# A change to a kernel

A Trainium2 kernel in raw Bass. Each change is traced through the code before it is run; then its result is given, and at the end why.

## The inputs

From the reference program:

~~~python
kernel_name = 'mk_pixart_seq_d4_seqx_r8_69a87d'
~~~

The reference program's inputs, by name, type and shape:

~~~text
x: float32 [4, 256, 128]
cond_1024: float32 [4, 128]
ctx_1024: float32 [4, 256, 128]
L0_xcond_ln_gamma: float32 [128]
L0_xcond_ln_beta: float32 [128]
L0_xcond_Wq: float32 [128, 128]
L0_xcond_Wk: float32 [128, 128]
L0_xcond_Wv: float32 [128, 128]
L0_xcond_router_W: float32 [384, 3]
L0_xcond_router_b: float32 [3]
L0_xcond_e_w1: float32 [3, 384, 256]
L0_xcond_e_b1: float32 [3, 256]
L0_xcond_e_w2: float32 [3, 256, 128]
L0_xcond_e_b2: float32 [3, 128]
L0_xcond_gate_w1: float32 [384, 128]
L0_xcond_gate_b1: float32 [128]
L0_xcond_gate_w2: float32 [128, 128]
L0_xcond_gate_b2: float32 [128]
L0_xcond_out_w: float32 [128, 128]
L0_xcond_out_b: float32 [128]
L1_xcond_Wq: float32 [128, 128]
L1_xcond_bq: float32 [128]
L1_xcond_Wkv: float32 [128, 256]
L1_xcond_bkv: float32 [256]
L1_xcond_Wp: float32 [128, 128]
L1_xcond_bp: float32 [128]
L1_xcond_Wss_q: float32 [128, 256]
L1_xcond_bss_q: float32 [256]
L1_xcond_Wss_kv: float32 [128, 256]
L1_xcond_bss_kv: float32 [256]
L2_xcond_ada_w: float32 [128, 768]
L2_xcond_ada_b: float32 [768]
L2_xcond_qkv_w: float32 [128, 384]
L2_xcond_qkv_b: float32 [384]
L2_xcond_self_o_w: float32 [128, 128]
L2_xcond_self_o_b: float32 [128]
L2_xcond_norm2_g: float32 [128]
L2_xcond_norm2_b: float32 [128]
L2_xcond_q_w: float32 [128, 128]
L2_xcond_q_b: float32 [128]
L2_xcond_kv_w: float32 [128, 256]
L2_xcond_kv_b: float32 [256]
L2_xcond_cross_o_w: float32 [128, 128]
L2_xcond_cross_o_b: float32 [128]
L2_xcond_mlp_w1: float32 [128, 512]
L2_xcond_mlp_b1: float32 [512]
L2_xcond_mlp_w2: float32 [512, 128]
L2_xcond_mlp_b2: float32 [128]
L3_xcond_w_ada: float32 [128, 1152]
L3_xcond_b_ada: float32 [1152]
L3_xcond_w_qkv: float32 [128, 384]
L3_xcond_b_qkv: float32 [384]
L3_xcond_w_so: float32 [128, 128]
L3_xcond_b_so: float32 [128]
L3_xcond_w_q: float32 [128, 128]
L3_xcond_b_q: float32 [128]
L3_xcond_w_kv: float32 [128, 256]
L3_xcond_b_kv: float32 [256]
L3_xcond_w_co: float32 [128, 128]
L3_xcond_b_co: float32 [128]
L3_xcond_w_m1: float32 [128, 1024]
L3_xcond_b_m1: float32 [1024]
L3_xcond_w_m2: float32 [512, 128]
L3_xcond_b_m2: float32 [128]
~~~

## The kernel

This version passes the check below. Parts that the changes do not touch are left out, as marked.

~~~python
from contextlib import ExitStack
import concourse.bass as bass
from concourse import mybir
F32 = mybir.dt.float32
BF16 = mybir.dt.bfloat16
ALU = mybir.AluOpType
ACT = mybir.ActivationFunctionType
AX_X = mybir.AxisListType.X
B, T, C = 4, 256, 128
NT = T // 128
SLOTS = 2
H, D = 16, 8
HP = H // 2
E3, HID0 = 3, 256
HID = 512
WIN, SHIFT = 64, 32
PARTS = 3
BLOCKS = 6
ROWS = BLOCKS * D
ROWSM = ROWS + 2
TURN_LAG = 1
VW = 32
PT_UNITS = 4
# ... lines 24 to 28 left out
MATS = {
# ... lines 30 to 48 left out
COLS = ["ln_g", "ln_b"] + [f"mod{i}" for i in range(14)] + [f"anchor{i}" for i in range(7)]
# ... lines 50 to 52 left out
ROWV = ["router", "e0", "e1", "e2", "g2", "out"] + [f"{x}{a}" for a in range(5) for x in ("bv", "bo")]
# ... lines 54 to 58 left out
LN_L0, LN_Q, LN_KV, LN_2A, LN_2C, LN_2M, LN_3A, LN_3C, LN_3M = range(9)
EPS = [1e-5, 1e-5, 1e-5, 1e-6, 1e-6, 1e-6, 1e-6, 1e-6, 1e-6]
UPDATES_BEFORE = [0, 1, 0, 2, 3, 4, 5, 6, 7]
A_L1, A_2S, A_2C, A_3W, A_3C = range(5)
NORMS_FOR = [LN_KV, LN_2A, LN_2C, LN_3A, LN_3C]
def sequence_steps():
    def norm(*ns):
        return [(1.0, ("stats", n)) for n in ns] + [(0.8, ("apply", n)) for n in ns] + [(1.0, ("turn", n)) for n in ns]
    def attention(a):
        steps = [(3.5, ("qkv", a)), (3.0, ("stack_write", a)), (3.5, ("stack_read", a))]
        if a == A_3C:
            for j in range(HP + TURN_LAG + 1):
                if j < HP:
                    steps += [(2.5, ("top", j)), (2.5, ("rest", j))]
                if TURN_LAG <= j < HP + TURN_LAG:
                    steps.append((0.5, ("topT", j - TURN_LAG)))
                if j >= TURN_LAG + 1:
                    steps.append((0.5, ("values", a, j - TURN_LAG - 1)))
        elif a == A_3W:
            steps += [(1.8, ("windows", u)) for u in range(2)]
            steps += [(1.0, ("maxT", a)), (2.5, ("max_rows", a))]
            steps += [(1.8, ("windows_T", u)) for u in range(2)]
            steps += [(2.0, ("window_values", h)) for h in range(2)]
        else:
            steps += [(1.2, ("scores", a, j)) for j in range(HP)]
            steps += [(1.0, ("maxT", a)), (2.5, ("max_rows", a))]
            for j in range(HP + 1):
                if j < HP:
                    steps.append((0.5, ("scores_T", a, j)))
# ... lines 88 to 95 stand in the diff
    steps += norm(LN_2A) + attention(A_2S)
    steps += norm(LN_2C) + attention(A_2C)
# ... lines 98 to 104 stand in the diff
    for s in range(SLOTS):
        at = s * SLOT_LAG
        for n, (takes, step) in enumerate(sequence_steps()):
            timed.append((at, s, n, step))
            at += takes
    return [(s, *step) for _, s, _, step in sorted(timed, key=lambda e: e[:3])]
def psum_plan(order):
    big, small = [], []
    for s, kind, *args in order:
        key = (s, kind, *args)
        if kind in ("gates", "l0_hidden", "l0_experts", "scores", "scores_T", "windows", "windows_T", "top", "topT", "out_natural",
                    "gelu", "swiglu", "swiglu_up"):
            big.append(key)
        elif kind in ("mods", "turn", "l0_scores", "l0_probs_turn", "l0_evidence", "l0_router", "l0_routed_turn", "maxT",
                      "out_turn", "project", "mlp2", "mlp3"):
            small.append(key)
        elif kind in ("l0_qkv", "qkv"):
# ... lines 122 to 126 left out
class Ring:
    def __init__(self, keys, size):
        self.size = size
        self.use = {k: n for n, k in enumerate(keys)}
        assert len(self.use) == len(keys)
# ... lines 132 to 135 left out
def chain_kernel(nc: bass.Bass, ins, out):
# ... lines 137 to 139 left out
    top_unit = {key: n for n, key in enumerate(top_order)}
    big_ring, small_ring = Ring(big_keys, NBIG), Ring(small_keys, NSMALL)
    with ExitStack() as ctx:
        def sb(name, shape, dt=F32):
            return ctx.enter_context(nc.sbuf_tensor(name, shape, dt))
        def sem(name):
            return ctx.enter_context(nc.semaphore(name))
        def per_slot_sb(name, shape, dt=F32):
            return [sb(f"{name}{s}", shape, dt) for s in range(SLOTS)]
        W = sb("weights", [128, MAT_COLS])
        cols = sb("cols", [128, len(COLS)])
        ident = sb("ident", [128, 128])
# ... lines 152 to 158 stand in the diff
        cx = per_slot_sb("cx", [128, NT, C])
        cT = per_slot_sb("cT", [128, T])
        cond = per_slot_sb("cond", [128, 1])
        tc_ = per_slot_sb("tanh_cond", [128, 1])
# ... lines 163 to 165 left out
        mod = per_slot_sb("mod", [128, 21])
        half_anchor = per_slot_sb("half_anchor", [128, 7])
        gates = per_slot_sb("gates", [128, 5, C])
        stats = per_slot_sb("stats", [128, 2, NT, 6])
        mv = per_slot_sb("mv", [128, 2, NT, 2])
        ve = per_slot_sb("ve", [128, 2, NT])
# ... lines 172 to 175 left out
        parts = per_slot_sb("parts", [128, PARTS, 2, T], BF16)
        resid = per_slot_sb("resid", [128, 2, T])
        Qs = per_slot_sb("Qs", [128, HP, T], BF16)
        Ks = per_slot_sb("Ks", [128, HP, T], BF16)
        V = per_slot_sb("V", [128, NT * H, VW])
        rowmax = per_slot_sb("rowmax", [128, NT, 2, HP])
        negmax = per_slot_sb("negmax", [16, 2, T], BF16)
        PT = per_slot_sb("PT", [128, 2 * PT_UNITS + 2, NT, T])
# ... lines 184 to 191 left out
        qk0 = resid
        on = [resid[s][:, 0, :].rearrange("p (t c) -> p t c", t=NT) for s in range(SLOTS)]
        hid = [PT[s][:, 0:4, :, :].rearrange("p a b t -> p (a b) t") for s in range(SLOTS)]
        th = [PT[s][:, 4:8, :, :].rearrange("p a b t -> p (a b) t") for s in range(SLOTS)]
# ... lines 196 to 204 stand in the diff
        e_all = sb("e_all", [128, 2, 4, T])
        e_rest = sb("e_rest", [128, 2, 4, T])
        ptop = sb("ptop", [128, CHOSEN_BUFS, 4, T])
        BIG = [ctx.enter_context(nc.psum_tensor(f"big{e}", [128, 2, 512], F32)) for e in range(NBIG)]
        SMALL = [ctx.enter_context(nc.psum_tensor(f"small{e}", [128, 512], F32)) for e in range(NSMALL)]
        OUT = [ctx.enter_context(nc.psum_tensor(f"out{s}", [128, 512], F32)) for s in range(SLOTS)]
        scratch = [nc.dram_tensor(f"parts_scratch{s}", (2, BLOCKS, 128, T), BF16, kind="Internal").ap()
                   for s in range(SLOTS)]
        big_full = [sem(f"big_full{e}") for e in range(NBIG)]
# ... lines 214 to 227 stand in the diff
            softmax0_step=4, router_step=4, router_exp=1, tanh0_done=2, silu0_step=2, routed_step=2,
            x_updated=8, out_full=10, out_free=10,
            part1_done=5, part2_done=5, parts_done=5, scratch_written=5 * 96, stacked=5 * 64,
            negmax_step=4, maxrow_loaded=4 * 64, rden_done=5, tanh3_done=1, swiglu_step=1,
        )
        S = {n: [sem(f"{n}{s}") for s in range(SLOTS)] for n in PER_SEQ}
# ... lines 234 to 240 stand in the diff
            return W[:, at + lo:at + (width if n is None else lo + n)]
        def col(name, n=1):
            return cols[:, COL[name]:COL[name] + n]
        def row(name):
            return rows3[:, ROW[name]:ROW[name] + 1, :].to_broadcast([3, NT, C])
        def of(name, s, it, k):
            assert 0 < k <= PER_SEQ[name], (name, k)
            return S[name][s], it * PER_SEQ[name] + k
# ... lines 249 to 263 left out
        def small_taken(it, key):
            f, v = small_is_free(it, key)
            return f, v + 1
        def tiles(it, free=(), taken=()):
# ... lines 268 to 288 left out
        def follow(it, steps):
            for s, kind, *args in order:
                if kind in steps:
# ... lines 292 to 303 stand in the diff
                sp.dma_start(cx[s][:, :, :], ins["ctx"][bass.ds(b, 1)].rearrange("b (t p) c -> p (b t) c", p=128)).then_inc(S["loaded"][s], 16)
            def stack_write(s, it, a):
                wr = S["scratch_written"][s]
                q_scr = scratch[s][0].rearrange("r c t -> c r t")
                k_scr = scratch[s][1].rearrange("r c t -> c r t")
                sp.wait_ge(*of("part1_done", s, it, a + 1))
                sp.dma_start(q_scr[:, 0:3], parts[s][:, 0:1, 0, :].to_broadcast([128, 3, T])).then_inc(wr, 16)
                sp.dma_start(k_scr[:, 5:6], parts[s][:, 0:1, 1, :]).then_inc(wr, 16)
                sp.wait_ge(*of("parts_done", s, it, a + 1))
                sp.dma_start(k_scr[:, 0:3], parts[s][:, 0:3, 1, :]).then_inc(wr, 16)
                sp.dma_start(k_scr[:, 3:5], parts[s][:, 0:2, 1, :]).then_inc(wr, 16)
                sp.dma_start(q_scr[:, 3:5], parts[s][:, 1:2, 0, :].to_broadcast([128, 2, T])).then_inc(wr, 16)
                sp.dma_start(q_scr[:, 5:6], parts[s][:, 2:3, 0, :]).then_inc(wr, 16)
            def stack_read(s, it, a):
                sp.wait_ge(*of("scratch_written", s, it, 96 * (a + 1)))
                for i, stacked in enumerate((Qs[s], Ks[s])):
                    for p in range(2):
                        src = scratch[s][i].rearrange("r (d p h) t -> p (r d) (h t)", p=2, d=D)[p]
                        dst = stacked[64 * p:64 * p + ROWS].rearrange("r h t -> r (h t)")
                        sp.dma_start(dst, src).then_inc(S["stacked"][s], 16)
            def max_rows(s, it, a):
                sp.wait_ge(*small_taken(it, (s, "maxT", a)))
                for part in range(2):
                    for p in range(2):
                        r = 64 * p + ROWS + part
                        sp.dma_start(Qs[s][r:r + 1, :, :], negmax[s][HP * p:HP * p + HP, part, :]).then_inc(S["maxrow_loaded"][s], 16)
            def store(s, it):
# ... lines 331 to 343 stand in the diff
                for t in tiles(it, free=[key], taken=taken):
                    pe.wait_ge(*t)
                for t in range(NT):
                    mm = pe.transpose(small(key)[:, t * 128:(t + 1) * 128], src(t), ident[:, :])
                mm.then_inc(small_ready(key), 1)
            def bias_rows(dst, name, ones, start=True):
                return pe.matmul(dst, ones[:, :], row(name), start=start, stop=False, skip_group_check=True)
            def natural(key, it, terms, name, ones=None, taken=()):
                for t in tiles(it, free=[key], taken=taken):
                    pe.wait_ge(*t)
                dst = small(key)
                bias_rows(nat(dst), name, ones3 if ones is None else ones)
                for t in range(NT):
                    for i, (a, m) in enumerate(terms):
                        mm = pe.matmul(dst[:, t * 128:(t + 1) * 128], a[:, t * 128:(t + 1) * 128], m, start=False,
                                       stop=(i == len(terms) - 1), skip_group_check=True)
# ... lines 360 to 365 stand in the diff
                    pe.matmul(small(key)[:, i:i + 1], w("mod", i * C, C), silu[s][:, :], start=True, stop=True)
                for i in range(7):
                    m = w(f"l0_w1_{i // 2}_2", (i % 2) * C, C) if i < 6 else w("l0_g1_2")
                    mm = pe.matmul(small(key)[:, 14 + i:15 + i], m, cond[s][:, :], start=True, stop=True)
# ... lines 370 to 375 stand in the diff
                    dst = big(key)[:, bank, 0:n * C]
                    pe.matmul(dst, ones3[:, :], rows3[:, ROW["gate0"] + lo:ROW["gate0"] + lo + n, :], start=True, stop=False, skip_group_check=True)
                    mm = pe.matmul(dst, siluB[s][:, :], w("gate", lo * C, n * C), start=False, stop=True, skip_group_check=True)
                mm.then_inc(big_ready(key), 1)
            def norm_turn(s, it, n):
# ... lines 381 to 386 stand in the diff
                pe.matmul(small(key)[:, 0:T], w("l0_q"), hT[s][:, :], start=True, stop=True)
                pe.matmul(small(key)[:, T:2 * T], w("l0_k"), cT[s][:, :], start=True, stop=True).then_inc(small_ready(key), 1)
                key = (s, "v")
# ... lines 390 to 393 left out
            def l0_scores(s, it):
                key = (s, "l0_scores")
                for t in tiles(it, free=[key], taken=[(s, "l0_qkv")]):
# ... lines 397 to 400 left out
            def l0_probs_turn(s, it):
                key = (s, "l0_probs_turn")
                pe.wait_ge(*of("softmax0_step", s, it, 4))
                pe.wait_ge(*small_is_free(it, key))
                for k in range(NT):
                    for t in range(NT):
                        mm = pe.transpose(small(key)[:, k * T + t * 128:k * T + (t + 1) * 128], p0[s][:, t, k * 128:(k + 1) * 128], ident[:, :])
                mm.then_inc(small_ready(key), 1)
            def l0_evidence(s, it):
# ... lines 410 to 415 left out
            def l0_router(s, it):
                key = (s, "l0_router")
                for t in tiles(it, free=[key], taken=[(s, "l0_evidence")]):
                    pe.wait_ge(*t)
                rw = w("l0_router")
                for t in range(NT):
                    dst = small(key)[:, 4 * t:4 * t + E3]
# ... lines 423 to 428 left out
            def l0_hidden(s, it, half):
                key = (s, "l0_hidden", half)
                pe.wait_ge(*big_is_free(it, key))
                for i in range(4 * half, min(4 * half + 4, 7)):
                    n = i - 4 * half
                    dst = big(key)[:, n // 2, (n % 2) * T:(n % 2 + 1) * T]
                    for j, act in enumerate((hT[s], kvT[s])):
                        m = w(f"l0_w1_{i // 2}_{j}", (i % 2) * C, C) if i < 6 else w(f"l0_g1_{j}")
                        mm = pe.matmul(dst, m, act[:, :], start=(j == 0), stop=(j == 1))
                mm.then_inc(big_ready(key), 1)
            def l0_experts(s, it):
# ... lines 440 to 442 left out
                for t in range(NT):
                    pe.matmul(big(key)[:, t, 0:E3 * C], twos3[:, :], rows3[:, ROW["e0"]:ROW["e0"] + E3, :], start=True, stop=False, skip_group_check=True)
# ... lines 445 to 450 left out
                pe.wait_ge(*big_taken(it, (s, "l0_experts")))
                turn((s, "l0_routed_turn"), s, lambda t: upd[s][:, t, :], it)
            def l0_out(s, it):
# ... lines 454 to 459 stand in the diff
                for t in tiles(it, free=[key], taken=norms):
                    pe.wait_ge(*t)
                pe.matmul(small(key)[:, 0:T], w(f"q{a}"), hT[s][:, :], start=True, stop=True)
                pe.matmul(small(key)[:, T:2 * T], w(f"k{a}"), kv[:, :], start=True, stop=True).then_inc(small_ready(key), 1)
                natural((s, "v", a), it, [(kv, w(f"v{a}"))], f"bv{a}")
            def scores(s, it, a, j):
# ... lines 466 to 469 left out
                for t in range(NT):
                    for p in range(2):
                        r = slice(64 * p, 64 * p + ROWS)
                        mm = pe.matmul(big(key)[:, p, t * T:(t + 1) * T], Qs[s][r, j, t * 128:(t + 1) * 128], Ks[s][r, j, :], start=True, stop=True)
# ... lines 474 to 484 left out
            def window_scores(s, it, key, turned):
# ... lines 486 to 489 left out
                pe.sem_inc(passed["pe"], 1)
                for i in range(4):
                    for wdw in range(T // WIN):
                        for p in range(2):
# ... lines 494 to 497 left out
                            dst = big(key)[64 * (wdw % 2):64 * (wdw % 2) + 64, p, c0:c0 + WIN]
# ... lines 499 to 526 left out
            def window_values(s, it, half):
# ... lines 528 to 532 left out
                pe.sem_inc(passed["pe"], 1)
# ... lines 534 to 552 left out
            def top_turn(s, it, j):
                key, g = (s, "topT", j), top_unit[s, j]
                pe.wait_ge(p_done, it * (SLOTS * HP) + g + 1)
# ... lines 556 to 575 left out
            def hidden(s, it, key, n, mat, lo):
                pe.wait_ge(*small_taken(it, (s, "turn", n)))
# ... lines 578 to 583 left out
            def swiglu_gate(s, it):
                hidden(s, it, (s, "swiglu"), LN_3M, "l3_w1", 0)
            def swiglu_up(s, it):
                hidden(s, it, (s, "swiglu_up"), LN_3M, "l3_w1", HID)
            def mlp_out(s, it, key, done, mat, name, ones):
                pe.wait_ge(*big_taken(it, done))
                natural(key, it, [(hid[s][:, i, :], w(mat, i * C, C)) for i in range(4)], name, ones)
            def mlp2(s, it):
                mlp_out(s, it, (s, "mlp2"), (s, "gelu"), "l2_w2", "l2_b2", ones3)
# ... lines 593 to 602 stand in the diff
                    l0_evidence=l0_evidence, l0_router=l0_router, l0_hidden=l0_hidden, l0_experts=l0_experts,
                    l0_routed_turn=l0_routed_turn, l0_out=l0_out, qkv=qkv, scores=scores, maxT=max_turn, scores_T=scores_T,
                    values=values, windows=windows, windows_T=windows_T, window_values=window_values, top=top, topT=top_turn,
                    out_natural=out_natural, out_turn=out_turn, project=project, gelu=gelu_hidden, mlp2=mlp2,
                    swiglu=swiglu_gate, swiglu_up=swiglu_up, mlp3=mlp3))
        @block.scalar
        def _(act):
            def tanh_cond(s, it):
                act.wait_ge(*of("loaded", s, it, 64))
                nc.scalar.activation(tc_[s][:, :], cond[s][:, :], ACT.Tanh, scale=0.5).then_inc(S["tanh_cond"][s], 1)
            def gates_out(s, it):
                key = (s, "gates")
                act.wait_ge(*big_filled(it, key))
                nc.scalar.copy(gates[s][:, 0:2, :].rearrange("p g c -> p (g c)"), big(key)[:, 0, 0:2 * C])
                nc.scalar.copy(gates[s][:, 2:5, :].rearrange("p g c -> p (g c)"), big(key)[:, 1, 0:3 * C]).then_inc(big_freed(key), 1)
            def take(s, it, key, dst, src):
                act.wait_ge(*small_filled(it, key))
                nc.scalar.copy(dst, src).then_inc(small_freed(key), 1)
            def norm_out(s, it, n):
                key = (s, "turn", n)
                if n == LN_L0:
# ... lines 624 to 630 left out
                dst, src = (kvT if n == LN_KV else hT)[s], small(key)
                if n == LN_3A:
                    nc.scalar.activation(dst[:, 0:T - SHIFT], src[:, SHIFT:T], ACT.Identity, scale=sc, bias=sh)
                    nc.scalar.activation(dst[:, T - SHIFT:T], src[:, 0:SHIFT], ACT.Identity, scale=sc, bias=sh).then_inc(small_freed(key), 1)
                else:
                    nc.scalar.activation(dst[:, :], src[:, 0:T], ACT.Identity, scale=sc, bias=sh).then_inc(small_freed(key), 1)
# ... lines 637 to 643 left out
            def l0_router_exp(s, it):
                act.wait_ge(*small_taken(it, (s, "l0_router")))
# ... lines 646 to 660 left out
            def first_parts(s, it, a):
# ... lines 662 to 664 left out
                nc.scalar.activation(parts[s][:, 0, 1, :], small(key)[:, T:2 * T], ACT.Identity, bias=col(f"bk{a}")).then_inc(S["part1_done"][s], 1)
# ... lines 666 to 684 left out
            def window_half_out(s, it, half):
                act.wait_ge(*of("out_full", s, it, 2 * A_3W + half + 1))
                dst = OT[s][:, :, :].rearrange("p g (t w q) -> p (g t) w q", t=NT, w=2)[:, :, half, :]
                nc.scalar.copy(dst, OUT[s][:, :].rearrange("p (g q) -> p g q", q=WIN)).then_inc(S["out_free"][s], 1)
# ... lines 689 to 696 left out
            def top_exp(s, it, j):
                key, g = (s, "top", j), top_unit[s, j]
                act.wait_ge(top_step, it * (SLOTS * HP * 4) + 4 * g + 2)
                if g >= 2:
                    act.wait_ge(p_done, it * (SLOTS * HP) + g - 1)
# ... lines 702 to 705 left out
            def rest_exp(s, it, j):
                g = top_unit[s, j]
                act.wait_ge(top_step, it * (SLOTS * HP * 4) + 4 * g + 4)
# ... lines 709 to 712 left out
            def chosen_out(s, it, j):
                key, c = (s, "topT", j), 2 * (j % PT_UNITS)
                act.wait_ge(*big_filled(it, key))
                nc.scalar.copy(PT[s][:, c:c + 2].rearrange("p a b t -> p a (b t)"), big(key)[:, :, :]).then_inc(big_freed(key), 1)
# ... lines 717 to 730 left out
            def l0_values_out(s, it):
                key = (s, "l0_qkv")
# ... lines 733 to 735 left out
            def l0_probs_out(s, it):
                key = (s, "l0_probs_turn")
                take(s, it, key, p0T[s][:, :, :].rearrange("p k t -> p (k t)"), small(key)[:, :])
            def l0_evidence_out(s, it):
                key = (s, "l0_evidence")
# ... lines 741 to 743 left out
                take(s, it, key, oT[s][:, :], small(key)[:, 0:T])
            for g in MATS:
                lo = GROUP_AT[g]
# ... lines 747 to 753 stand in the diff
                    l0_evidence=l0_evidence_out, l0_router=l0_router_exp, l0_hidden=l0_tanh, l0_routed_turn=l0_routed_out,
                    l0_out=l0_gate_tanh, qkv=first_parts, scores_T=probabilities, windows_T=window_probabilities,
                    values=half_out, window_values=window_half_out, top=top_exp, rest=rest_exp, topT=chosen_out,
                    out_turn=output_out, gelu=gelu, swiglu=swiglu_tanh))
        @block.vector
        def _(dve):
            def cond_silu(s, it):
                dve.wait_ge(*of("tanh_cond", s, it, 1))
                nc.vector.scalar_tensor_tensor(out=silu[s][:, :], in0=tc_[s][:, :], scalar=1.0, in1=cond[s][:, :],
                                               op0=ALU.add, op1=ALU.mult).then_inc(S["silu_step"][s], 1)
                dve.wait_ge(*of("silu_step", s, it, 1))
                nc.vector.tensor_scalar(silu[s][:, :], silu[s][:, :], 0.5, None, ALU.mult).then_inc(S["silu_step"][s], 1)
                nc.vector.tensor_copy(condB[s][:, :], cond[s][:, 0:1].to_broadcast([128, 128])).then_inc(S["silu_step"][s], 1)
                dve.wait_ge(*of("silu_step", s, it, 2))
                nc.vector.tensor_copy(siluB[s][:, :], silu[s][:, 0:1].to_broadcast([128, 128])).then_inc(S["silu_step"][s], 1)
            def mods_out(s, it):
                key = (s, "mods")
                dve.wait_ge(*small_filled(it, key))
                nc.vector.tensor_tensor(mod[s][:, :], small(key)[:, 0:21], col("mod0", 21), ALU.add).then_inc(small_freed(key), 1)
                dve.wait_ge(*small_taken(it, key))
                nc.vector.tensor_scalar(mod[s][:, 0:7], mod[s][:, 0:7], 1.0, None, ALU.add).then_inc(S["mod_step"][s], 1)
                nc.vector.tensor_scalar(half_anchor[s][:, :], mod[s][:, 14:21], 0.5, None, ALU.mult).then_inc(S["mod_step"][s], 1)
            def norm_stats(s, it, n):
                src = cx if n == LN_KV else x
                if n == LN_L0:
                    dve.wait_ge(*of("loaded", s, it, 64))
                elif n != LN_KV:
                    dve.wait_ge(*of("x_updated", s, it, UPDATES_BEFORE[n]))
                for t in range(NT):
                    last = nc.vector.bn_stats(stats[s][:, n % 2, t, :], src[s][:, t, :])
                last.then_inc(S["bn_done"][s], 1)
                dve.wait_ge(*of("bn_done", s, it, n + 1))
                dve.sem_inc(passed["dve"], 1)
# ... lines 787 to 792 stand in the diff
                for t in range(NT):
                    last = nc.vector.tensor_scalar(xn[s][:, n % 2, t, :], src[s][:, t, :], mv[s][:, n % 2, t, 0:1],
                                                   rstd[s][:, n % 2, t:t + 1], ALU.subtract, ALU.mult)
                last.then_inc(S["xn_done"][s], 1)
            def l0_max(s, it):
                key = (s, "l0_scores")
# ... lines 799 to 802 left out
                nc.vector.tensor_scalar(nm0[s][:, :], m0[s][:, :], -SCALE0, None, ALU.mult).then_inc(S["softmax0_step"][s], 1)
            def l0_normalise(s, it):
                dve.wait_ge(*small_taken(it, (s, "l0_scores")))
                nc.vector.reciprocal(m0[s][:, :], z0[s][:, :]).then_inc(S["softmax0_step"][s], 1)
                dve.wait_ge(*of("softmax0_step", s, it, 3))
                for t in range(NT):
                    last = nc.vector.tensor_scalar(p0[s][:, t, :], p0[s][:, t, :], m0[s][:, t:t + 1], None, ALU.mult)
# ... lines 810 to 818 left out
            def l0_router_norm(s, it):
                dve.wait_ge(*of("router_exp", s, it, 1))
                nc.vector.tensor_reduce(rm[s][:, :], rl[s][:, :, :], AX_X, ALU.add).then_inc(S["router_step"][s], 1)
# ... lines 822 to 824 left out
                nc.vector.scalar_tensor_tensor(out=rl[s][:, :, :], in0=rl[s][:, :, :], scalar=0.5,
                                               in1=rm[s][:, :].unsqueeze(2).to_broadcast([128, NT, E3]),
                                               op0=ALU.mult, op1=ALU.mult).then_inc(S["router_step"][s], 1)
            def l0_silu(s, it, half):
# ... lines 829 to 831 left out
                nc.vector.tensor_scalar(th[s][:, lo:hi, :], th[s][:, lo:hi, :], 1.0, None, ALU.add).then_inc(S["silu0_step"][s], 1)
# ... lines 833 to 853 left out
            def l0_update(s, it):
                key = (s, "l0_out")
                dve.wait_ge(*small_taken(it, (s, "l0_gate")))
                dve.wait_ge(*small_filled(it, key))
                nc.vector.scalar_tensor_tensor(out=upd[s][:, :, :], in0=th[s][:, 7, :].rearrange("p (t c) -> p t c", t=NT), scalar=1.0,
                                               in1=nat(small(key)), op0=ALU.add, op1=ALU.mult).then_inc(small_freed(key), 1)
                dve.wait_ge(*small_taken(it, key))
                nc.vector.scalar_tensor_tensor(out=x[s][:, :, :], in0=upd[s][:, :, :], scalar=0.5, in1=x[s][:, :, :],
                                               op0=ALU.mult, op1=ALU.add).then_inc(S["x_updated"][s], 1)
            def update(s, it, key, gate=None, factor=1.0):
                dve.wait_ge(*small_filled(it, key))
                if gate is None:
                    nc.vector.tensor_tensor(upd[s][:, :, :], nat(small(key)), x[s][:, :, :], ALU.add).then_inc(small_freed(key), 1)
                    dve.wait_ge(*small_taken(it, key))
                    nc.vector.tensor_copy(x[s][:, :, :], upd[s][:, :, :]).then_inc(S["x_updated"][s], 1)
                else:
                    g = GATE[gate]
                    nc.vector.scalar_tensor_tensor(out=upd[s][:, :, :], in0=nat(small(key)), scalar=factor,
                                                   in1=gates[s][:, g:g + 1, :].to_broadcast([128, NT, C]),
                                                   op0=ALU.mult, op1=ALU.mult).then_inc(small_freed(key), 1)
                    dve.wait_ge(*small_taken(it, key))
                    nc.vector.tensor_tensor(x[s][:, :, :], upd[s][:, :, :], x[s][:, :, :], ALU.add).then_inc(S["x_updated"][s], 1)
            def residues(s, it, a):
                key = (s, "qkv", a)
                dve.wait_ge(*of("part1_done", s, it, a + 1))
                for i, b in enumerate((f"bq{a}", f"bk{a}")):
# ... lines 880 to 885 stand in the diff
                for p in range(2):
                    last = nc.vector.tensor_reduce(rowmax[s][:, :, p, 4 * u:4 * u + 4],
                                                   big(key)[:, p, :].rearrange("q (w i k) -> q w i k", w=NT, k=WIN), AX_X, ALU.max)
# ... lines 889 to 895 left out
            def minus_maxima(s, it, a):
                key = (s, "maxT", a)
                dve.wait_ge(*small_filled(it, key))
                nc.vector.tensor_scalar(negmax[s][:, 0, :], small(key)[0:16, 0:T], -1.0, None, ALU.mult).then_inc(S["negmax_step"][s], 1)
                dve.wait_ge(*of("negmax_step", s, it, a + 1))
                nc.vector.scalar_tensor_tensor(out=negmax[s][:, 1, :], in0=small(key)[0:16, 0:T], scalar=-1.0, in1=negmax[s][:, 0, :],
                                               op0=ALU.mult, op1=ALU.subtract).then_inc(small_freed(key), 1)
            def normalise(s, it, a):
                key = (s, "out_natural", a)
                dve.wait_ge(*big_filled(it, key))
                o = big(key)[:, :, :].rearrange("p t (h d) -> p t h d", d=VW)
                den = rden[s][:, :].rearrange("p (t h) -> p t h", t=NT)
                nc.vector.reciprocal(den, o[:, :, :, D]).then_inc(S["rden_done"][s], 1)
# ... lines 909 to 913 left out
            def top_16(s, it, j):
# ... lines 915 to 919 left out
                dve.sem_inc(passed["dve"], 1)
# ... lines 921 to 923 left out
                if g >= 2:
                    dve.wait_ge(e_done, it * (SLOTS * HP) + g - 1)
# ... lines 926 to 931 left out
                dve.sem_inc(passed["dve"], 1)
# ... lines 933 to 936 left out
                dve.sem_inc(passed["dve"], 1)
# ... lines 938 to 940 left out
            def swiglu(s, it):
                ka = (s, "swiglu")
                dve.wait_ge(*of("tanh3_done", s, it, 1))
                nc.vector.tensor_scalar(th[s][:, 0:4, :], th[s][:, 0:4, :], 1.0, None, ALU.add).then_inc(S["swiglu_step"][s], 1)
                dve.wait_ge(*of("swiglu_step", s, it, 1))
                for i in range(4):
                    last = nc.vector.scalar_tensor_tensor(out=hid[s][:, i, :], in0=big(ka)[:, i // 2, (i % 2) * T:(i % 2 + 1) * T],
                                                          scalar=col(f"l3_b1_{i}"), in1=th[s][:, i, :], op0=ALU.add, op1=ALU.mult)
                last.then_inc(big_freed(ka), 1)
            def swiglu_up(s, it):
                ka, kb = (s, "swiglu"), (s, "swiglu_up")
                for t in [big_taken(it, ka), big_filled(it, kb)]:
                    dve.wait_ge(*t)
                for i in range(4):
                    last = nc.vector.scalar_tensor_tensor(out=hid[s][:, i, :], in0=big(kb)[:, i // 2, (i % 2) * T:(i % 2 + 1) * T],
                                                          scalar=col(f"l3_b1_{4 + i}"), in1=hid[s][:, i, :], op0=ALU.add, op1=ALU.mult)
                last.then_inc(big_freed(kb), 1)
            def project_out(s, it, a):
                update(s, it, (s, "project", a), {A_2S: "l2a", A_3W: "l3a", A_3C: "l3c"}.get(a))
            def mlp2_out(s, it):
                update(s, it, (s, "mlp2"), "l2m")
            def mlp3_out(s, it):
                update(s, it, (s, "mlp3"), "l3m", 0.5)
            both = range(SLOTS)
            for f in big_free + small_free:
# ... lines 966 to 992 stand in the diff
                    l0_router=l0_router_max, l0_router_norm=l0_router_norm, l0_hidden=l0_silu, l0_experts=l0_route,
                    l0_out=l0_update, qkv=residues, scores=maxima, windows=window_maxima, maxT=minus_maxima, top=top_16,
                    out_natural=normalise, project=project_out, mlp2=mlp2_out, swiglu=swiglu, swiglu_up=swiglu_up, mlp3=mlp3_out))
# ... lines 996 to 1013 stand in the diff
                if g >= CHOSEN_BUFS:
                    t, i = top_order[g - CHOSEN_BUFS]
# ... lines 1016 to 1025 stand in the diff
    from concourse.bass_utils import run_bass_kernel_spmd
    a = {k: np.asarray(v) for k, v in inputs.items()}
    l0, l1, l2, l3 = ({k[len(p):]: v for k, v in a.items() if k.startswith(p)} for p in
                      ("L0_xcond_", "L1_xcond_", "L2_xcond_", "L3_xcond_"))
    turn = [(2 * h2 + p) * D + d for d in range(D) for p in range(2) for h2 in range(HP)]
# ... lines 1031 to 1033 left out
    qkvo = [
        (l1["Wq"], l1["bq"], thirds(l1["Wkv"], 0), thirds(l1["bkv"], 0), thirds(l1["Wkv"], 1), thirds(l1["bkv"], 1), l1["Wp"], l1["bp"]),
        (*(f(l2[n], i) for i in (0, 1, 2) for f, n in ((thirds, "qkv_w"), (thirds, "qkv_b"))), l2["self_o_w"], l2["self_o_b"]),
        (l2["q_w"], l2["q_b"], thirds(l2["kv_w"], 0), thirds(l2["kv_b"], 0), thirds(l2["kv_w"], 1), thirds(l2["kv_b"], 1), l2["cross_o_w"], l2["cross_o_b"]),
        (*(f(l3[n], i) for i in (0, 1, 2) for f, n in ((thirds, "w_qkv"), (thirds, "b_qkv"))), l3["w_so"], l3["b_so"]),
        (l3["w_q"], l3["b_q"], thirds(l3["w_kv"], 0), thirds(l3["b_kv"], 0), thirds(l3["w_kv"], 1), thirds(l3["b_kv"], 1), l3["w_co"], l3["b_co"]),
    ]
    q_ss, kv_ss, ada2, ada3 = (l1["Wss_q"], l1["bss_q"]), (l1["Wss_kv"], l1["bss_kv"]), (l2["ada_w"], l2["ada_b"]), (l3["w_ada"], l3["b_ada"])
    scales = [(*q_ss, 0), (*kv_ss, 0), (*ada2, 1), (*ada2, 4), (*ada3, 1), (*ada3, 4), (*ada3, 7)]
    shifts = [(*q_ss, 1), (*kv_ss, 1), (*ada2, 0), (*ada2, 3), (*ada3, 0), (*ada3, 3), (*ada3, 6)]
    gates = [(*ada2, 2), (*ada2, 5), (*ada3, 2), (*ada3, 5), (*ada3, 8)]
    def by_rows(m):
        return np.concatenate([m[i * C:(i + 1) * C] for i in range(m.shape[0] // C)], axis=1)
    mats = {"l0_q": l0["Wq"], "l0_k": l0["Wk"], "l0_v": l0["Wv"], "l0_router": by_rows(l0["router_W"]), "l0_g2": l0["gate_w2"], "l0_out": l0["out_w"],
            "mod": np.concatenate([thirds(m, i) for m, _, i in scales + shifts], axis=1),
            "gate": np.concatenate([thirds(m, i) for m, _, i in gates], axis=1),
            "l2_w1": l2["mlp_w1"], "l2_w2": by_rows(l2["mlp_w2"]), "l3_w1": l3["w_m1"], "l3_w2": by_rows(l3["w_m2"])}
    vecs = {"ln_g": l0["ln_gamma"], "ln_b": l0["ln_beta"], "n2_g": l2["norm2_g"], "n2_b": l2["norm2_b"], "anchor6": l0["gate_b1"]}
    rows = {"router": l0["router_b"], "g2": l0["gate_b2"], "out": l0["out_b"], "l2_b2": l2["mlp_b2"], "l3_b2": l3["b_m2"]}
    for i in range(3):
        mats[f"l0_g1_{i}"] = l0["gate_w1"][i * C:(i + 1) * C]
    for e in range(E3):
        rows[f"e{e}"] = l0["e_b2"][e]
        for i in range(3):
            mats[f"l0_w1_{e}_{i}"] = l0["e_w1"][e, i * C:(i + 1) * C]
        for i in range(2):
            mats[f"l0_w2_{e}_{i}"] = l0["e_w2"][e, i * C:(i + 1) * C]
            vecs[f"anchor{2 * e + i}"] = l0["e_b1"][e, i * C:(i + 1) * C]
    for i, (_, b, n) in enumerate(scales + shifts):
        vecs[f"mod{i}"] = thirds(b, n)
    for i, (_, b, n) in enumerate(gates):
        rows[f"gate{i}"] = thirds(b, n)
    for n, (wq, bq, wk, bk, wv, bv, wo, bo) in enumerate(qkvo):
        mats[f"q{n}"], mats[f"k{n}"], mats[f"v{n}"], mats[f"o{n}"] = wq[:, turn], wk[:, turn], wv[:, plain], wo
        vecs[f"bq{n}"], vecs[f"bk{n}"], rows[f"bv{n}"], rows[f"bo{n}"] = bq[turn], bk[turn], bv, bo
    for i in range(4):
# ... lines 1070 to 1088 stand in the diff
    out = nc.dram_tensor("out", (B, T, C), F32, kind="ExternalOutput").ap()
    chain_kernel(nc, ins, out)
    r = run_bass_kernel_spmd(nc, [{f"in_{n}": v for n, v in arrays.items()}], core_ids=[0])
    return r.results[0]["out"]
~~~

## The check

Each version is built for the chip and then run in the instruction-level simulator with its race detector on. The run must end, and the outputs must be finite and agree with the reference within bounds. A version can fail by a data race, a semaphore race, a deadlock, NaN or inf, wrong values, a read of memory that it has not written, or a refusal by the build. The simulator fills memory that was never written with NaN and refuses most reads of bytes that still belong to an earlier tile. The race detector takes semaphore waits and drains, with what follows from them, as order. Queue order serves between TensorE's matmuls and transposes, except in the row-tile case below; on another engine it does not order a compute instruction's write after an earlier compute instruction's read, whatever the distance. It also counts as data races, when nothing orders them, two engines on one PSUM bank and 32-partition quadrant, reads included; two matmuls from different row tiles of one tiling mode into one bank and quadrant; and two Pool instructions in which different Q7 cores both read or both write the same 16 partitions, the cores being counted from each operand's start partition. A wait on an engine's compute instruction covers its earlier compute instructions. Most reads of SBUF or PSUM bytes last written under another tensor's name are refused, padding included.

## Change 1, to the kernel above

~~~diff
--- before.py
+++ after.py
@@ -88,8 +88,9 @@
                 if j >= 1:
                     steps.append((1.7, ("values", a, j - 1)))
         return steps + [(1.5, ("out_natural", a)), (1.0, ("out_turn", a)), (1.5, ("project", a))]
-    steps = [(1.0, ("cond",)), (2.0, ("mods",)), (1.0, ("gates",))] + norm(LN_L0)
-    steps += [(1.5, ("l0_qkv",)), (2.5, ("l0_scores",)), (1.0, ("l0_normalise",)), (1.2, ("l0_probs_turn",)), (1.2, ("l0_evidence",)),
+    steps = [(1.0, ("cond",))] + norm(LN_L0)
+    steps += [(1.5, ("l0_qkv",)), (2.5, ("l0_scores",)), (1.0, ("l0_normalise",)), (1.2, ("l0_probs_turn",)), (0.6, ("mods",)),
+              (1.2, ("l0_evidence",)), (0.6, ("gates",)),
               (2.0, ("l0_router",)), (1.0, ("l0_router_norm",)), (2.5, ("l0_hidden", 0)), (2.5, ("l0_hidden", 1)),
               (1.5, ("l0_experts",)), (1.5, ("l0_routed_turn",)), (2.5, ("l0_out",))]
     steps += norm(LN_Q, LN_KV) + attention(A_L1)
@@ -98,7 +99,7 @@
     steps += norm(LN_2M) + [(2.0, ("gelu",)), (2.5, ("mlp2",))]
     steps += norm(LN_3A) + attention(A_3W)
     steps += norm(LN_3C) + attention(A_3C)
-    steps += norm(LN_3M) + [(2.0, ("swiglu",)), (2.5, ("swiglu_up",)), (2.5, ("mlp3",)), (1.0, ("store",))]
+    steps += norm(LN_3M) + [(2.0, ("swiglu",)), (2.5, ("swiglu_up",)), (2.5, ("mlp3",)), (1.0, ("store",)), (2.0, ("reload",))]
     return steps
 def schedule():
     timed = []
@@ -152,7 +153,8 @@
         rows3 = sb("rows3", [3, len(ROWV), C], BF16)
         ones3 = sb("ones3", [3, 128], BF16)
         twos3 = sb("twos3", [3, 128], BF16)
-        partmask = sb("partmask", [3, 2])
+        rowf = sb("row_vectors", [len(ROWV), C])
+        row_parts = sb("row_parts", [len(ROWV), PARTS, C], BF16)
         minus_half = sb("minus_half", [128, NT])
         half_b = sb("half_b", [128, 4])
         x = per_slot_sb("x", [128, NT, C])
@@ -196,9 +198,6 @@
         OT = [PT[s][:, 8:10].rearrange("p a b t -> p (a b) t") for s in range(SLOTS)]
         p0 = [PT[s][:, 8, :, :] for s in range(SLOTS)]
         p0T = [PT[s][:, 9, :, :] for s in range(SLOTS)]
-        NR = len(ROWV) * C
-        rowf = PT[0][0:3].rearrange("p a b t -> p (a b t)")[:, 0:NR]
-        rowr = PT[1][0:3].rearrange("p a b t -> p (a b t)")[:, 0:NR]
         s1 = sb("s1", [128, 2, 4, T])
         m8 = sb("m8", [128, 2, 2, 4, 8])
         ntop = sb("ntop", [128, 2, 4])
@@ -214,14 +213,13 @@
         big_free = [sem(f"big_free{e}") for e in range(NBIG)]
         small_full = [sem(f"small_full{e}") for e in range(NSMALL)]
         small_free = [sem(f"small_free{e}") for e in range(NSMALL)]
-        cols_loaded, ident_loaded, rows_loaded, mask_loaded = (
-            sem("cols_loaded"), sem("ident_loaded"), sem("rows_loaded"), sem("mask_loaded"))
+        cols_loaded, ident_loaded, rows_loaded = sem("cols_loaded"), sem("ident_loaded"), sem("rows_loaded")
         group_loaded = {g: sem(f"{g}_loaded") for g in MATS}
         const_set = sem("const_set")
         pool_const = sem("pool_const")
         passed = {e: sem(f"passed_{e}") for e in ("sp", "pe", "dve", "pool")}
         split_step = sem("split_step")
-        rows_split = sem("rows_split")
+        rows_spread = sem("rows_spread")
         PER_SEQ = dict(
             loaded=64, stored=16, tanh_cond=1, silu_step=4, mod_step=2,
             bn_done=9, mv_done=9, ve_done=9, rstd_done=9, xn_done=9,
@@ -234,7 +232,8 @@
         top_step = sem("top_step")
         e_done = sem("e_done")
         p_done = sem("p_done")
-        CONSTS = 2 + SLOTS + 1
+        CONSTS = 3
+        POOL_CONSTS = 1 + 4 * SLOTS
         block = ctx.enter_context(nc.Block())
         def w(name, lo=0, n=None):
             at, width = MAT_AT[name]
@@ -292,12 +291,7 @@
                     steps[kind](s, it, *args)
         @block.sync
         def _(sp):
-            sp.dma_start(cols[:, :], ins["cols"]).then_inc(cols_loaded, 16)
-            sp.dma_start(ident[:, :], ins["ident"]).then_inc(ident_loaded, 16)
-            sp.dma_start(rowf, ins["rows"]).then_inc(rows_loaded, 16)
-            sp.dma_start(partmask[:, :], ins["partmask"]).then_inc(mask_loaded, 16)
-            def load_inputs(s, it):
-                b = it * SLOTS + s
+            def load_inputs(s, b):
                 sp.dma_start(x[s][:, :, :], ins["x"][bass.ds(b, 1)].rearrange("b (t p) c -> p (b t) c", p=128)).then_inc(S["loaded"][s], 16)
                 sp.dma_start(cond[s][:, :], ins["condT"][bass.ds(b, 1)].rearrange("b p o -> p (b o)")).then_inc(S["loaded"][s], 16)
                 sp.dma_start(cT[s][:, :], ins["ctxT"][bass.ds(b, 1)].rearrange("b p t -> p (b t)")).then_inc(S["loaded"][s], 16)
@@ -331,13 +325,24 @@
                 sp.wait_ge(*of("x_updated", s, it, 8))
                 sp.sem_inc(passed["sp"], 1)
                 sp.dma_start(out[bass.ds(it * SLOTS + s, 1)].rearrange("b (t p) c -> p (b t) c", p=128), x[s][:, :, :]).then_inc(S["stored"][s], 16)
+            def reload(s, it):
+                sp.wait_ge(*of("stored", s, it, 16))
+                sp.sem_inc(passed["sp"], 1)
+                load_inputs(s, it * SLOTS + (SLOTS + s))
+            sp.dma_start(rowf[:, :], ins["rows"]).then_inc(rows_loaded, 16)
+            for s in range(SLOTS):
+                load_inputs(s, s)
+                if s == 0:
+                    sp.dma_start(cols[:, :], ins["cols"]).then_inc(cols_loaded, 16)
+                    sp.dma_start(ident[:, :], ins["ident"]).then_inc(ident_loaded, 16)
+            sp.wait_ge(split_step, 5)
+            for i in range(PARTS):
+                sp.dma_start(rows3[i:i + 1, :, :], row_parts[:, i, :]).then_inc(rows_spread, 16)
+            sp.wait_ge(pool_const, POOL_CONSTS)
             with sp.Fori(0, B // SLOTS) as it:
-                for s in range(SLOTS):
-                    load_inputs(s, it)
-                follow(it, dict(stack_write=stack_write, stack_read=stack_read, max_rows=max_rows, store=store))
-                for s in range(SLOTS):
-                    sp.wait_ge(*of("stored", s, it, 16))
-                sp.sem_inc(passed["sp"], 1)
+                follow(it, dict(stack_write=stack_write, stack_read=stack_read, max_rows=max_rows, store=store, reload=reload))
+            for s in range(SLOTS):
+                sp.wait_ge(S["loaded"][s], 64 * (B // SLOTS + 1))
         @block.tensor
         def _(pe):
             def turn(key, s, src, it, taken=()):
@@ -360,6 +365,8 @@
                 mm.then_inc(small_ready(key), 1)
             def mods(s, it):
                 key = (s, "mods")
+                pe.wait_ge(group_loaded["l0"], 16)
+                pe.wait_ge(group_loaded["mod"], 16)
                 pe.wait_ge(*of("silu_step", s, it, 2))
                 pe.wait_ge(*small_is_free(it, key))
                 for i in range(14):
@@ -370,6 +377,7 @@
                 mm.then_inc(small_ready(key), 1)
             def gate_rows(s, it):
                 key = (s, "gates")
+                pe.wait_ge(rows_spread, 16 * PARTS)
                 pe.wait_ge(*of("silu_step", s, it, 4))
                 pe.wait_ge(*big_is_free(it, key))
                 for bank, lo, n in ((0, 0, 2), (1, 2, 3)):
@@ -381,6 +389,7 @@
                 pe.wait_ge(*of("xn_done", s, it, n + 1))
                 turn((s, "turn", n), s, lambda t: xn[s][:, n % 2, t, :], it)
             def l0_qkv(s, it):
+                pe.wait_ge(group_loaded["early"], 16)
                 key = (s, "l0_qkv")
                 for t in tiles(it, free=[key], taken=[(s, "turn", LN_L0)]):
                     pe.wait_ge(*t)
@@ -454,6 +463,7 @@
                 natural((s, "l0_gate"), it, [(hid[s][:, 6, :], w("l0_g2"))], "g2", twos3)
                 natural((s, "l0_out"), it, [(oT[s], w("l0_out"))], "out", taken=[(s, "l0_routed_turn")])
             def qkv(s, it, a):
+                pe.wait_ge(group_loaded["l1" if a == A_L1 else "l2" if a in (A_2S, A_2C) else "l3"], 16)
                 kv = {A_L1: kvT, A_2S: hT, A_2C: cT, A_3W: hT, A_3C: cT}[a][s]
                 key = (s, "qkv", a)
                 norms = [(s, "turn", NORMS_FOR[a])] + [(s, "turn", LN_Q)] * (a == A_L1)
@@ -593,10 +603,8 @@
             def mlp3(s, it):
                 mlp_out(s, it, (s, "mlp3"), (s, "swiglu_up"), "l3_w2", "l3_b2", twos3)
             pe.wait_ge(ident_loaded, 16)
-            pe.wait_ge(rows_split, 1)
             pe.wait_ge(const_set, CONSTS)
-            for g in MATS:
-                pe.wait_ge(group_loaded[g], 16)
+            pe.wait_ge(pool_const, POOL_CONSTS)
             with pe.Fori(0, B // SLOTS) as it:
                 follow(it, dict(
                     mods=mods, gates=gate_rows, turn=norm_turn, l0_qkv=l0_qkv, l0_scores=l0_scores, l0_probs_turn=l0_probs_turn,
@@ -747,7 +755,6 @@
                 n = sum(c for _, c in MATS[g])
                 act.dma_start(W[:, lo:lo + n], ins["mats"][:, lo:lo + n]).then_inc(group_loaded[g], 16)
             act.wait_ge(cols_loaded, 16)
-            act.wait_ge(const_set, CONSTS)
             with act.Fori(0, B // SLOTS) as it:
                 follow(it, dict(
                     cond=tanh_cond, gates=gates_out, turn=norm_out, l0_qkv=l0_values_out, l0_scores=l0_exp, l0_probs_turn=l0_probs_out,
@@ -787,6 +794,8 @@
                 for t in range(NT):
                     last = nc.vector.bn_aggr(mv[s][:, n % 2, t, :], stats[s][:, n % 2, t, :])
                 last.then_inc(S["mv_done"][s], 1)
+                dve.wait_ge(*of("mv_done", s, it, n + 1))
+                nc.vector.tensor_scalar(ve[s][:, n % 2, :], mv[s][:, n % 2, :, 1], EPS[n], None, ALU.add).then_inc(S["ve_done"][s], 1)
             def norm_apply(s, it, n):
                 src = cx if n == LN_KV else x
                 dve.wait_ge(*of("rstd_done", s, it, n + 1))
@@ -880,6 +889,11 @@
                     last = nc.vector.scalar_tensor_tensor(out=resid[s][:, i, :], in0=small(key)[:, i * T:(i + 1) * T], scalar=col(b),
                                                           in1=parts[s][:, 0, i, :], op0=ALU.add, op1=ALU.subtract)
                 last.then_inc(small_freed(key), 1)
+                dve.wait_ge(*small_taken(it, key))
+                nc.vector.tensor_copy(parts[s][:, 1, :, :], resid[s][:, :, :]).then_inc(S["part2_done"][s], 1)
+                dve.wait_ge(*of("part2_done", s, it, a + 1))
+                nc.vector.tensor_tensor(parts[s][:, 2, :, :], resid[s][:, :, :], parts[s][:, 1, :, :], ALU.subtract)\
+                    .then_inc(S["parts_done"][s], 1)
             def window_maxima(s, it, u):
                 key = (s, "windows", u)
                 dve.wait_ge(*big_filled(it, key))
@@ -966,27 +980,15 @@
                 dve.sem_inc(f, 1)
             nc.vector.memset(ones3[:, :], 1.0).then_inc(const_set, 1)
             nc.vector.memset(twos3[:, :], 2.0).then_inc(const_set, 1)
-            for s in both:
-                for p in (32, 96):
-                    nc.vector.memset(Ks[s][p:p + 32, :, :], 1.0)
-                nc.vector.memset(V[s][:, :, D + 1:VW], 0.0)
-                nc.vector.memset(V[s][:, :, D:D + 1], 1.0).then_inc(const_set, 1)
+            dve.wait_ge(rows_loaded, 16)
+            for i in range(PARTS):
+                nc.vector.tensor_copy(row_parts[:, i, :], rowf[:, :]).then_inc(split_step, 1)
+                if i < PARTS - 1:
+                    dve.wait_ge(split_step, 2 * i + 1)
+                    nc.vector.tensor_tensor(rowf[:, :], rowf[:, :], row_parts[:, i, :], ALU.subtract).then_inc(split_step, 1)
+                    dve.wait_ge(split_step, 2 * i + 2)
             dve.wait_ge(cols_loaded, 16)
             nc.vector.tensor_scalar(half_b[:, :], col("l3_b1_0", 4), 0.5, None, ALU.mult).then_inc(const_set, 1)
-            dve.wait_ge(rows_loaded, 16)
-            dve.wait_ge(mask_loaded, 16)
-            flat3 = rows3[:, :, :].rearrange("p r c -> p (r c)")
-            nc.vector.tensor_copy(flat3, rowf).then_inc(split_step, 1)
-            dve.wait_ge(split_step, 1)
-            nc.vector.scalar_tensor_tensor(out=rowr, in0=flat3, scalar=partmask[:, 0:1], in1=rowf, op0=ALU.mult, op1=ALU.add)\
-                .then_inc(split_step, 1)
-            dve.wait_ge(split_step, 2)
-            nc.vector.tensor_copy(flat3, rowr).then_inc(split_step, 1)
-            dve.wait_ge(split_step, 3)
-            nc.vector.scalar_tensor_tensor(out=rowr, in0=flat3, scalar=partmask[:, 1:2], in1=rowr, op0=ALU.mult, op1=ALU.add)\
-                .then_inc(split_step, 1)
-            dve.wait_ge(split_step, 4)
-            nc.vector.tensor_copy(flat3, rowr).then_inc(rows_split, 1)
             with dve.Fori(0, B // SLOTS) as it:
                 follow(it, dict(
                     cond=cond_silu, mods=mods_out, stats=norm_stats, apply=norm_apply, l0_scores=l0_max, l0_normalise=l0_normalise,
@@ -996,18 +998,8 @@
         @block.gpsimd
         def _(pool):
             def inverse_root(s, it, n):
-                pool.wait_ge(*of("mv_done", s, it, n + 1))
-                pool.sem_inc(passed["pool"], 1)
-                nc.gpsimd.tensor_scalar(ve[s][:, n % 2, :], mv[s][:, n % 2, :, 1], EPS[n], None, ALU.add).then_inc(S["ve_done"][s], 1)
                 pool.wait_ge(*of("ve_done", s, it, n + 1))
                 nc.gpsimd.tensor_tensor(rstd[s][:, n % 2, :], ve[s][:, n % 2, :], minus_half[:, :], ALU.pow).then_inc(S["rstd_done"][s], 1)
-            def further_parts(s, it, a):
-                pool.wait_ge(*small_taken(it, (s, "qkv", a)))
-                pool.sem_inc(passed["pool"], 1)
-                nc.gpsimd.tensor_copy(parts[s][:, 1, :, :], resid[s][:, :, :]).then_inc(S["part2_done"][s], 1)
-                pool.wait_ge(*of("part2_done", s, it, a + 1))
-                nc.gpsimd.tensor_tensor(parts[s][:, 2, :, :], resid[s][:, :, :], parts[s][:, 1, :, :], ALU.subtract)\
-                    .then_inc(S["parts_done"][s], 1)
             def chosen(s, it, j):
                 g = top_unit[s, j]
                 pool.wait_ge(e_done, it * (SLOTS * HP) + g + 1)
@@ -1016,10 +1008,16 @@
                     pool.wait_ge(*big_filled(it, (t, "topT", i)))
                 nc.gpsimd.tensor_tensor(ptop[:, g % CHOSEN_BUFS, :, :], e_all[:, g % 2, :, :], e_rest[:, g % 2, :, :], ALU.subtract)\
                     .then_inc(p_done, 1)
-            nc.gpsimd.memset(minus_half[:, :], -0.5).then_inc(pool_const, 1)
-            pool.wait_ge(pool_const, 1)
+            constants = [(minus_half[:, :], -0.5)]
+            for s in range(SLOTS):
+                constants += [(Ks[s][p:p + 32, :, :], 1.0) for p in (32, 96)]
+                constants += [(V[s][:, :, D + 1:VW], 0.0), (V[s][:, :, D:D + 1], 1.0)]
+            assert len(constants) == POOL_CONSTS
+            for n, (dst, value) in enumerate(constants):
+                nc.gpsimd.memset(dst, value).then_inc(pool_const, 1)
+                pool.wait_ge(pool_const, n + 1)
             with pool.Fori(0, B // SLOTS) as it:
-                follow(it, dict(stats=inverse_root, qkv=further_parts, rest=chosen))
+                follow(it, dict(stats=inverse_root, rest=chosen))
 def kernel(**inputs):
     import numpy as np
     import concourse.bacc as bacc
@@ -1070,19 +1068,20 @@
         vecs[f"l2_b1_{i}"] = l2["mlp_b1"][i * C:(i + 1) * C]
     for i in range(8):
         vecs[f"l3_b1_{i}"] = l3["b_m1"][i * C:(i + 1) * C]
+    def with_more(v):
+        return np.concatenate([v, v[:SLOTS]], axis=0)
     row_block = np.zeros((len(ROWV), C), np.float32)
     for name, i in ROW.items():
         row_block[i, :rows[name].shape[0]] = rows[name]
     arrays = {
-        "x": np.ascontiguousarray(a["x"]),
-        "ctx": np.ascontiguousarray(a["ctx_1024"]),
-        "ctxT": np.ascontiguousarray(np.transpose(a["ctx_1024"], (0, 2, 1))),
-        "condT": np.ascontiguousarray(a["cond_1024"][:, :, None]),
+        "x": with_more(a["x"]),
+        "ctx": with_more(a["ctx_1024"]),
+        "ctxT": with_more(np.transpose(a["ctx_1024"], (0, 2, 1))),
+        "condT": with_more(a["cond_1024"][:, :, None]),
         "mats": np.ascontiguousarray(np.concatenate([mats[n] for g in MATS.values() for n, _ in g], axis=1)),
         "cols": np.ascontiguousarray(np.stack([vecs[n] for n in COLS], axis=1)),
-        "rows": np.ascontiguousarray(np.stack([row_block.reshape(-1)] * PARTS)),
+        "rows": row_block,
         "ident": np.eye(128, dtype=np.float32),
-        "partmask": np.array([[0, 0], [-1, 0], [-1, -1]], np.float32),
     }
     nc = bacc.Bacc("TRN2", target_bir_lowering=False, num_devices=1)
     ins = {n: nc.dram_tensor(f"in_{n}", v.shape, mybir.dt.from_np(v.dtype), kind="ExternalInput").ap() for n, v in arrays.items()}
~~~

### Trace

Step 1, the hunks in order.
- `sequence_steps`: `mods` moves to just after `l0_probs_turn`, `gates` to after `l0_evidence`. A `reload` step follows `store`.
- Buffers: `partmask` goes; `rowf` [23,128] F32 and `row_parts` [23,3,128] BF16 get tensors of their own in place of views of `PT`.
- Semaphores: `rows_spread` replaces `rows_split`, and `mask_loaded` goes. `CONSTS = 3`, `POOL_CONSTS = 1 + 4*2 = 9`.
- SP: initial loads move ahead of the loop, `reload` goes inside it, three DMAs fill `rows3`, and there is a closing wait on `loaded`.
- PE: per-group weight waits inside the steps, a `rows_spread` wait, a `pool_const` wait.
- ACT: loses its `const_set` wait.
- DVE: computes `ve`, parts 1 and 2, and the row split. The memsets of `Ks` and `V` leave it.
- Pool: loses `ve` and `further_parts`, gains nine memsets.
- Host: four inputs grow to 6 batches; `rows` becomes [23,128].

Step 2, the row split. `rows_loaded` is awaited first. i=0: copy gives `split_step` 1, wait 1, subtract gives 2, wait 2. i=1: copy 3, wait 3, subtract 4, wait 4. i=2: copy 5. Each in-place write of `rowf` follows a wait on the copy that read it, and each copy follows a wait on the subtraction. SP's `sp.wait_ge(split_step, 5)` covers all three parts. Both SBUF inputs of the subtraction start at partition 0, so the quadrants agree.

Step 3, spreading. `rows3[i:i+1, :, :]` is [1,23,128] and `row_parts[:, i, :]` is [23,128]: 2944 elements each in the same order, both BF16, so the DMA makes no cast. The kept `max_rows` DMA has the same shape pair, [1,8,T] from [8,T]. Partition i receives part i, and the ones matmul over 3 partitions sums the parts. Which PE instruction reads `rows3` first? `gate_rows` waits for `rows_spread` 48. Before it come the turns, `l0_qkv`, scores, the probabilities' turn, `mods` and evidence; `ROWV` has no bias row for the l0 projections, and the visible lines of these steps use none. Lines 390–393 and 410–415 are left out. PE waits in its own stream, and slot 1 starts later, so slot 0's `gate_rows` guards the rest.

Step 4, loads and `loaded`. Initial: 4 DMAs per slot, 64. Trip 0 waits for 64; reload in trip 0 brings 128, which trip 1 awaits; reload in trip 1 brings 192, the closing value 64*(2+1). Batch indices for reload are 2+s, then 4+s, at most 5 against 6 batches.

Step 5, does reload overwrite something still read? It waits on `stored` for its slot, so the store's read of `x` is over, and that store waited for `x_updated` 8. That increment is DVE's last update, issued after DVE's waits on PE's `mlp3`. PE's reads of `cT` (last in `qkv` of A_3C) and of `cond` (in `mods`) are earlier PE instructions; ACT's tanh was awaited by DVE through `tanh_cond`; `cx` is read only by DVE. All four buffers are ordered. The next trip's ACT tanh and DVE stats wait for `loaded`, so `tc_`, `silu`, `mod` and `gates` also follow the old readers through that chain.

Step 6, could the moved `mods` and `gates` form a cycle? PE, ACT and DVE all follow one `order`, and the PSUM rings are built from that same order, so every free-slot wait points at an earlier step. `LN_L0` has a separate branch in `norm_out`, with `ln_g`/`ln_b` among the columns; lines 624–630 are left out, so whether only the other branch waits for `mod_step` is not visible. A wait there by `LN_L0` would be a cycle, but the separate branch points the other way. `half_anchor` is used at `l0_hidden`, after `mods`; DVE has then also passed the router step. `gates` is first used by a later update.

Step 7, weights. `l0_qkv` waits "early", `mods` waits "l0" and "mod", `qkv` the layer's group. MLP weights of layers 2 and 3 come after a `qkv` that waits for "l2" or "l3". The contents of `MATS` are left out, so membership (of `gate`, for one) cannot be confirmed; the names fit the first use.

Step 8, ACT without `const_set`. It reads `half_b` in `swiglu_tanh`, which needs PE's swiglu matmuls; PE waited `const_set` 3 (ones3, twos3, half_b) before its loop. The order follows through PE.

Step 9, Pool constants. 1 + 2*(2+2) = 9, each followed by a wait, so no two Pool memsets overlap. `Ks` rows 32–63 hold ones, and the stacked DMAs overwrite rows up to 47; SP waits for `pool_const` 9 first, so rows 48 and 49 remain 1. PE waits for 9 too, which covers `V`. ACT's writes to `V` follow PE output.

Step 10, `ve` on DVE. It waits `mv_done` n+1, which the Trainium skill's VectorE page calls for, since a same-engine read-after-write is not safe by itself. Does the write collide with Pool's older read of `ve[n%2]`? DVE's `norm_apply` for n-2 (n=7 or 8 of the previous trip for n=1 or 0) waited `rstd_done`, so Pool's read is over. Pool's new `rstd` write waits for `ve_done`, after DVE's apply of n-2.

Step 11, parts on DVE. `small_taken` on the qkv key covers the write of `resid`; the copy sets `part2_done`, awaited at a+1 before the subtraction; `parts_done` reaches a+1, as SP expects. Older DMA reads of parts 1 and 2 ended before `scratch_written`, then `stacked`, then PE's scores, then DVE. The next write of `resid`, or of its alias `on`, comes after that same chain from `parts_done`, so the write after a read on DVE is ordered.

Step 12, host side. `with_more` of a transposed array may keep a transposed memory layout, where `ascontiguousarray` stood before. Values and shape are right; only a consumer of raw memory would be troubled, and the code shows none. Space grows by 512 + 768 bytes per partition; the total cannot be formed.

Step 13, weighing. No fault was found on the printed lines. The riskiest new access is the reload of `x`, `cond`, `cT` and `cx` inside the loop, closed by `sp.wait_ge(*of("stored", s, it, 16))` behind `x_updated` 8. Left over are the unseen group contents, the unseen `norm_out` branch and the array layout. The forecast is a pass.

Verdict before the run: it passes the check (chance of passing: 83 in 100).

### Result

The version passed the check.

## Why change 1 passed

A near version failed with a data race:

~~~text
RaceCondition: Serialization hazard (Pool instruction with Q7 core 2 writing SBUF partitions 32-47 then Pool instruction with Q7 core 0 writing SBUF partitions 32-47): the earlier instruction is Pool instruction #5 and engine Pool is only synchronized with Pool instructions through #4 when the current instruction issues; two Q7 cores both reading, or both writing, the same 16 SBUF partitions at the same time can corrupt data and hang the Pool engine (seen on trn2 hardware). Make the Pool engine wait for the earlier instruction's completion before it issues the current one.
Earlier instruction:
[cut]
~~~

From that version to this one:

~~~diff
--- before.py
+++ after.py
@@ -234,5 +234,5 @@
         p_done = sem("p_done")
         CONSTS = 3
-        POOL_CONSTS = 1 + 2 * SLOTS
+        POOL_CONSTS = 1 + 4 * SLOTS
         block = ctx.enter_context(nc.Block())
         def w(name, lo=0, n=None):
@@ -1009,11 +1009,12 @@
                 nc.gpsimd.tensor_tensor(ptop[:, g % CHOSEN_BUFS, :, :], e_all[:, g % 2, :, :], e_rest[:, g % 2, :, :], ALU.subtract)\
                     .then_inc(p_done, 1)
-            nc.gpsimd.memset(minus_half[:, :], -0.5).then_inc(pool_const, 1)
+            constants = [(minus_half[:, :], -0.5)]
             for s in range(SLOTS):
-                for p in (32, 96):
-                    nc.gpsimd.memset(Ks[s][p:p + 32, :, :], 1.0)
-                nc.gpsimd.memset(V[s][:, :, D + 1:VW], 0.0).then_inc(pool_const, 1)
-                nc.gpsimd.memset(V[s][:, :, D:D + 1], 1.0).then_inc(pool_const, 1)
-            pool.wait_ge(pool_const, POOL_CONSTS)
+                constants += [(Ks[s][p:p + 32, :, :], 1.0) for p in (32, 96)]
+                constants += [(V[s][:, :, D + 1:VW], 0.0), (V[s][:, :, D:D + 1], 1.0)]
+            assert len(constants) == POOL_CONSTS
+            for n, (dst, value) in enumerate(constants):
+                nc.gpsimd.memset(dst, value).then_inc(pool_const, 1)
+                pool.wait_ge(pool_const, n + 1)
             with pool.Fori(0, B // SLOTS) as it:
                 follow(it, dict(stats=inverse_root, rest=chosen))
~~~

The easiest break is the run of nine Pool memsets, eight of which this version moves from DVE to `gpsimd`. `minus_half` and `V[s]` start at partition 0, so core 2 writes partitions 32-47. `Ks[s][p:p + 32, :, :]` with p = 32 starts at 32, so core 0 writes those same partitions.

The deciding rule is in the check and the message: cores are counted from each operand's start partition, and two cores may not both write the same 16 partitions at once. The GPSIMD page adds that consecutive Pool instructions are no barrier between cores.

Here each memset increments `pool_const`, and `pool.wait_ge(pool_const, n + 1)` follows before the next. The count is 1 + 4*2 = 9, and the assert ties it to the list.

The near version waited once, after all nine memsets, and the `Ks` memsets had no increment. Its message names core 2, then core 0, on 32-47: likely `minus_half` then `Ks[0]` at 32, the first such pair in issue order. A `V[0]` memset then `Ks[1]` would have the same form.

In the kernel before the change, DVE did the `Ks` and `V` memsets; Pool's only memset was `minus_half`.

On a chip. No chip run of this version is shown, and a pass in the simulator leaves that open.

The trace in hindsight. Step 9 decided it: "each followed by a wait, so no two Pool memsets overlap". That closes the hazard, though it does not name the clash of cores 2 and 0 on partitions 32-47.

Step 1 is false in one count: Pool "gains nine memsets" should be eight, since the memset of `minus_half` was on Pool before the change; nine is the number it then has.

Step 12 is false in one count: "Space grows by 512 + 768 bytes per partition" leaves out the removed `partmask`, 2 F32 values or 8 bytes, so the named tensors add 1272.

Steps 3, 6, 7 and 12 left doubts on unprinted lines or on the consumer of the arrays: l0 bodies, the `LN_L0` branch, `MATS` membership, array layout, total space. The pass settles these for the build and the simulator only.

To carry over. When memsets move to Pool, count the Q7 cores from each operand's start partition, and check that a completion wait or an explicit drain stands between two instructions whose different cores write the same 16 partitions.
